# A change to a kernel

A Trainium2 kernel in raw Bass. Each change is traced through the code before it is run; then its result is given, and at the end why.

## The inputs

From the reference program:

~~~python
kernel_name = 'mk_decoder_preln_d2_seqx_r4_6d35db'
~~~

The reference program's inputs, by name, type and shape:

~~~text
x: float32 [16, 256, 256]
ctx_1024: float32 [16, 77, 256]
mask_BxS2_bk1: bool [16, 77]
mask_SxS2_bk1: bool [256, 77]
L0_attn_w_qkv: float32 [256, 768]
L0_attn_b_qkv: float32 [768]
L0_attn_w_out: float32 [256, 256]
L0_attn_b_out: float32 [256]
L0_xattn_Wq: float32 [256, 256]
L0_xattn_bq: float32 [256]
L0_xattn_Wk: float32 [256, 256]
L0_xattn_bk: float32 [256]
L0_xattn_Wv: float32 [256, 256]
L0_xattn_bv: float32 [256]
L0_xattn_Wo: float32 [256, 256]
L0_xattn_bo: float32 [256]
L0_ffn_w1: float32 [8, 256, 512]
L0_ffn_b1: float32 [8, 512]
L0_ffn_w2: float32 [8, 512, 512]
L0_ffn_b2: float32 [8, 512]
L0_ffn_w3: float32 [8, 512, 256]
L0_ffn_b3: float32 [8, 256]
L0_ffn_gate_w: float32 [256, 8]
L0_ffn_gate_b: float32 [8]
L1_attn_Wq: float32 [256, 256]
L1_attn_Wk: float32 [256, 256]
L1_attn_Wv: float32 [256, 256]
L1_attn_Wo: float32 [256, 256]
L1_xattn_Wq: float32 [256, 256]
L1_xattn_bq: float32 [256]
L1_xattn_Wk: float32 [256, 256]
L1_xattn_bk: float32 [256]
L1_xattn_Wv: float32 [256, 256]
L1_xattn_bv: float32 [256]
L1_xattn_Wo: float32 [256, 256]
L1_xattn_bo: float32 [256]
L1_ffn_w_gate: float32 [768, 256]
L1_ffn_w_up: float32 [768, 256]
L1_ffn_w_down: float32 [256, 768]
~~~

## The kernel

This version passes the check below. Parts that the changes do not touch are left out, as marked.

~~~python
import concourse.bass as bass
from concourse import mybir
from contextlib import ExitStack, contextmanager
F32 = mybir.dt.float32
F32R = mybir.dt.float32r
BF16 = mybir.dt.bfloat16
I16 = mybir.dt.int16
U16 = mybir.dt.uint16
U8 = mybir.dt.uint8
I32 = mybir.dt.int32
U32 = mybir.dt.uint32
ALU = mybir.AluOpType
ACT = mybir.ActivationFunctionType
AX = mybir.AxisListType
B, S, D = 16, 256, 256
S2 = 77
S2P = S2 + 1
H = 16
HD = D // H
P = 128
KC = D // P
ST = S // P
TILES = B * ST
EPS = 1e-5
MASKED = -float(2 ** 100)
# ... lines 26 to 32 left out
def semaphores(nc, phase):
    taken = []
    def sem(name):
        taken.append(nc.alloc_semaphore(f"{phase}_{name}"))
# ... lines 37 to 40 left out
def inverse_deviation(nc, pool, ln, par, chain, n, done):
    nc.gpsimd.tensor_tensor(ln["var_eps"][par][:], ln["mv"][par][:, :, 1], ln["eps"][:], ALU.add).then_inc(chain, 1)
    pool.wait_ge(chain, n + 1)
    nc.gpsimd.tensor_tensor(ln["rstd"][par][:], ln["var_eps"][par][:], ln["half"][:], ALU.pow).then_inc(done, 1)
def gate(engine, passed):
    engine.sem_inc(passed, 1)
# ... lines 47 to 66 left out
PAIRS_H = H // 2
NQ = H // 4
MAXW = 72
LEAST_SCORE = -3.0e38
class Layer:
    def __init__(self, kind, w, context, masks, masks_T):
        self.kind, self.w, self.context, self.masks, self.masks_T = kind, w, context, masks, masks_T
        self.cross = kind in ("cross_pad", "cross_mask")
        self.biased = w["bq"] is not None
        self.nk = S2 if self.cross else S
        self.nkc = S2P if self.cross else S
        self.ktiles = 1 if self.cross else ST
        self.krows = S2 if self.cross else P
        self.pairs = GROUP[kind]
        self.groups = PAIRS_H // self.pairs
        if kind == "window":
            w1 = P + R
            self.direct = [(0, 0, w1, 0), (1, S - w1, w1, w1)]
            self.shifted = [(0, 0, w1, 0), (1, S - w1, w1, w1)]
            self.queries = [(0, 2, S - w1, w1, 0)]
        elif kind == "causal":
            self.direct = [(1, 0, S, 0), (0, 0, P, S)]
            self.shifted = [(1, P, P, 0), (0, 0, S, P)]
            self.queries = [(P, 1, 0, P, 0), (0, 1, 0, S, P)]
        else:
            self.direct = [(0, 0, S2P, 0), (1, 0, S2P, S2P)]
            self.shifted = [(0, 0, S, 0)]
            self.queries = [(0, 1, 0, S, 0)]
        self.cut = kind in ("window", "causal")
        self.width1 = sum(n for _, _, n, _ in self.direct)
        self.width2 = sum(n for _, _, n, _ in self.shifted)
R = 32
LOGITS, RANKS = 160, 176
NE, FH = 8, 512
TM = 128
MT = (2 * B * S + NE * (TM - 1)) // TM
# ... lines 103 to 105 left out
class Route:
    def __init__(self, nc, ctx, a, room):
        def sb(name, shape, dt):
            return ctx.enter_context(nc.sbuf_tensor(f"moe_{name}", shape, dt))
# ... lines 110 to 122 left out
        self.rows = [room[:, i * ST * D:(i + 1) * ST * D].rearrange("p (s d) -> p s d", s=ST) for i in range(4)]
        self.rowsT = room[:, 4 * ST * D:4 * ST * D + KC * S].rearrange("p (k t) -> p k t", k=KC)
        self.weight, self.bias = a["L0_ffn_gate_w"], a["L0_ffn_gate_b"]
        self.slots_dram = nc.dram_tensor("moe_slots_dram", [SLOTS, D], F32).ap()
        self.y_dram = nc.dram_tensor("moe_y_dram", [MT * TM, D], F32).ap()
    def spare(self, n):
        return self.slots_dram[NE * REGION + n * TM:NE * REGION + n * TM + TM, :].rearrange("(s p) d -> p s d", p=P)
# ... lines 130 to 136 stand in the diff
    XN_RING = 4 if route else 1
    tag = layers_in[0].kind
    with ExitStack() as ctx:
        def sb(name, shape, dt):
            return ctx.enter_context(nc.sbuf_tensor(f"{tag}_{name}", shape, dt))
        def pb(name, shape):
            return ctx.enter_context(nc.psum_tensor(f"{tag}_{name}", shape, F32))
        sem = ctx.enter_context(semaphores(nc, tag))
# ... lines 145 to 151 left out
        masked = sb("masked", [P, 8, S], BF16)
        m_tok = sb("m_tok", [P, 2, 2, 4, ST], F32)
# ... lines 154 to 162 left out
        if merge:
            got = [sb(f"got{i}", [P, ST, 2, D], F32) for i in range(2)]
            got_pos = [sb(f"got_pos{i}", [P, ST, 2], U32) for i in range(2)]
        if tail or route:
            last_ln = layernorm_tiles(lambda name, shape, dt: sb(f"last_{name}", shape, dt))
            last_xn = [sb("last_xn", [P, ST, D], F32)[:]] if tail else route.rows
# ... lines 169 to 191 left out
        for L in layers_in:
# ... lines 193 to 212 left out
                L.pad_u8 = sb("pad_u8", [P, B, S2], U8)
                L.padT_u8 = sb("padT_u8", [S2, B], U8)
                L.pad_rows = sb("pad_rows", [P, B, S2P], BF16)
                L.padT = sb("padT", [S2, B], F32)
                L.pad_now = [sb(f"pad_now{i}", [P, S2P], BF16) for i in range(2)]
        ps1 = pb("ps1", [P, 2, 512])
# ... lines 219 to 221 left out
        loaded = [sem(f"loaded{i}") for i in range(NL)]
# ... lines 223 to 234 left out
        dve_passed = sem("dve_passed")
# ... lines 236 to 238 left out
        biased = sem("biased")
# ... lines 240 to 243 left out
        pad_ready = sem("pad_ready")
# ... lines 245 to 256 left out
        s1_mm = sem("s1_mm")
        s1_max = sem("s1_max")
# ... lines 259 to 298 left out
        slots_cast = sem("slots_cast")
        noted = sem("noted")
        total_mm = sem("total_mm")
        table = sem("table")
        ends = sem("ends")
        zeroed = sem("zeroed")
        shifted_gates = sem("shifted_gates")
# ... lines 306 to 312 stand in the diff
        bank = lambda k: misc[:, k, :]
        xT_ps = bank(0).rearrange("p (k t) -> p k t", k=KC)
        q_ps = bank(1).rearrange("p (k t) -> p k t", k=KC)
        o_heads = misc[:, :, :].rearrange("p s (h d) -> p (s h) d", d=VW)
        rows_of = (slice(0, 64), slice(64, 128))
        STACK_DMAS = 8
        CTX_COPIES = (CTX_TILES + 1) // 2 * len(crosses)
        ctx_ps = lambda n: (ps2[:, 0, :], ps2[:, 1, :], pso[:, 1, :])[n % 3].rearrange("p (k t) -> p k t", k=KC)
        def k_ps(L):
            return bank(0)[:, 0:KC * L.nk].rearrange("p (k t) -> p k t", k=KC)
        def v_ps(L):
            return bank(1)[:, 0:L.ktiles * D].rearrange("p (k h d) -> p (k h) d", k=L.ktiles, d=HD)
        def steps(engine, step):
            done = 0
            for r in range(NL):
                first, turns = B * r + 4, 5
                if merge and r == 0:
                    turns = 4
                if tail and r == NL - 1:
# ... lines 332 to 344 left out
        def in_merge(ref, lead):
            return bool(merge) and ref + lead < B
        def in_tail(ref, lag):
            return bool(tail or route) and N - B <= ref - lag < N
# ... lines 349 to 354 left out
        def layer_at(ref, lag=0):
            return layers_in[(ref - lag) // B]
        def before(t, ref, lag):
            r = (ref - lag) // B
            return sum(L.groups for L in layers_in[0:r]) * B + (t - lag - r * B) * layers_in[r].groups
        def upto(t, ref, lag, n=1):
# ... lines 361 to 363 left out
        def row_of(i, s):
            return x_sb[:, bass.ds(i * ST + s, 1), :].squeeze(1)
# ... lines 366 to 368 left out
        def x_at(t, ref):
            r = ref // B
            return x_sb[:, bass.ds((t - r * B) * ST, ST), :]
        def item(t, ref):
            return t - (ref // B) * B
        with nc.Block() as block:
            @block.sync
            def _(sp):
                def load_layer(r):
                    L, w = layers_in[r], layers_in[r].w
                    for name, tile in (("wq", L.wq), ("wk", L.wk), ("wv", L.wv), ("wo", L.wo)):
                        sp.dma_start(tile[:], w[name].rearrange("(k p) n -> p k n", p=P)).then_inc(loaded[r], 16)
                        if L.biased and name != "wo":
                            bias = {"wq": L.bq, "wk": L.bk, "wv": L.bv}[name]
                            with nc.allow_non_contiguous_dma(reason="a bias a partition"):
                                sp.dma_start(bias[:], w["b" + name[1]].rearrange("(k p) -> p k", p=P)).then_inc(loaded[r], 16)
                    if L.biased:
                        sp.dma_start(L.bo[:], w["bo"].rearrange("(o n) -> o n", o=1)).then_inc(loaded[r], 16)
                    if L.kind == "cross_mask":
                        sp.dma_start(L.mask_u8[:], L.masks.rearrange("(s p) k -> p s k", p=P)).then_inc(loaded[r], 16)
# ... lines 389 to 396 stand in the diff
                    x_view, _, x_second, x_loaded = load
                    sp.dma_start(x_sb[:, ST:TILES // 4, :], x_view[:, ST:TILES // 4, :]).then_inc(x_second, 16)
                if merge:
                    sp.wait_ge(got_in[0], 64)
                for L in crosses:
                    whole = CTX_TILES - 1
                    sp.dma_start(L.ctx_rows[:, 0:whole, :],
                                 L.context[0:whole * P, :].rearrange("(t p) d -> p t d", p=P)).then_inc(ctx_loaded, 16)
                    sp.dma_start(L.ctx_rows[0:B * S2 - whole * P, whole, :], L.context[whole * P:B * S2, :])\
# ... lines 406 to 408 left out
                if load:
                    for n in range(1, 4):
                        quarter = slice(n * TILES // 4, (n + 1) * TILES // 4)
                        sp.dma_start(x_sb[:, quarter, :], x_view[:, quarter, :]).then_inc(x_loaded, 16)
                if route:
                    with nc.allow_non_contiguous_dma(reason="eight columns"):
                        sp.dma_start(gate_w[:], route.weight.rearrange("(k p) e -> p k e", p=P)).then_inc(route_loaded, 16)
                        sp.dma_start(gate_b[:], route.bias.rearrange("(o e) -> o e", o=1).to_broadcast([P, NE]))\
                          .then_inc(route_loaded, 16)
                def halve_masks():
                    for r, L in enumerate(layers_in):
                        if L.mask_key is None:
                            continue
                        sp.wait_ge(scaled[r], 1)
                        nat = L.mask_nat[-1][:]
                        for part in rows_of:
                            for half in range(2):
                                sp.dma_start(L.mask_key[part, half, :], nat[rows_of[half], :]).then_inc(halved, 16)
                def store(t, ref):
                    e, par = tail_item(t, 4), ref % 2
                    sp.wait_ge(added, t - 3)
                    sp.dma_start(tail.rows_dram[:, bass.ds(e * ST, ST), :], x_sb[:, bass.ds(e * ST, ST), :])\
                      .then_inc(last_stored[par], 16)
                def step(t, ref):
                    par = ref % 2
                    if tail and in_tail(ref, 4):
# ... lines 435 to 443 left out
                    nk = layer_at(ref).nk
                    for hf in range(2):
                        if hf == 0:
                            sp.wait_ge(q_lo, t + 1)
                            sp.wait_ge(q_hi, t + 1)
                        if active(ref, 2):
                            C = layer_at(ref, 2)
                            sp.wait_ge(s2_mm, before(t, ref, 2) + C.groups // 2 * (hf + 1))
                        elif active(ref, 1):
                            sp.wait_ge(s1_mm, layer_at(ref, 1).groups // 2 * hf + 1)
                        pairs = slice(4 * hf, 4 * hf + 4)
                        for n in range(4):
                            rows = slice(n, n + 4 * 31 + 1, 4)
                            sp.dma_start(q_pair[par][rows, pairs, :].bitcast(F32),
                                         q_parts[par][:, n % 2, hf, :].bitcast(F32)).then_inc(stacked[hf], 16)
                        if hf == 0:
                            sp.wait_ge(k_lo, t + 1)
                            sp.wait_ge(k_hi, t + 1)
                        for n in range(4):
                            rows = slice(n, n + 4 * 31 + 1, 4)
                            sp.dma_start(k_pair[par][rows, pairs, 0:nk].bitcast(F32),
                                         k_parts[par][:, n // 2, hf, 0:nk].bitcast(F32)).then_inc(stacked[hf], 16)
                steps(sp, step)
                if route:
                    sp.wait_ge(ends, 1)
                    for e in range(NE):
                        at = sp.value_load(end_row[0:1, e:e + 1], min_val=0, max_val=SLOTS - TM)
                        sp.dma_start(route.slots_dram[bass.ds(at, TM), :].rearrange("(s p) d -> p s d", p=P), route.zeros[:])\
# ... lines 472 to 475 left out
            def _(pool):
                nc.gpsimd.memset(ln["eps"][:], EPS)
                nc.gpsimd.memset(ln["half"][:], -0.5).then_inc(pool_chain, 1)
                for L in layers_in:
                    if not L.biased:
# ... lines 481 to 483 left out
                pool.sem_inc(begun, 1)
                def constants():
                    nc.gpsimd.memset(ones_row[:], 1.0)
                    nc.gpsimd.memset(m_cols[:].bitcast(F32), 0.0)
                    nc.gpsimd.memset(m_rows[:].bitcast(F32), 0.0)
                    for L in layers_in:
# ... lines 490 to 497 stand in the diff
                    op.then_inc(last_chain, 1)
                    pool.wait_ge(last_chain, 1)
                    selected = 0
                    for L in layers_in:
                        if L.kind == "window":
                            w1 = P + R
                            for first, off in ((0, 0), (w1, R)):
                                m = L.mask_nat[0][:, first:first + w1]
                                nc.gpsimd.affine_select(out=m, in_=m, compare_op=ALU.is_ge, fill=MASKED,
# ... lines 507 to 510 left out
                                nc.gpsimd.affine_select(out=m, in_=m, compare_op=ALU.is_ge, fill=MASKED,
# ... lines 512 to 514 left out
                        if L.kind == "causal":
                            for m, sign in zip(L.mask_nat, (1,)):
                                nc.gpsimd.affine_select(out=m[:, P:3 * P], in_=m[:, P:3 * P], compare_op=ALU.is_ge, fill=MASKED,
# ... lines 518 to 544 left out
                def add_bias(t, ref):
# ... lines 546 to 548 left out
                    gate(pool, pool_passed)
                    row = in_x(t, ref)
                    for s in range(ST):
                        op = nc.gpsimd.tensor_tensor(row(t, s), row(t, s), L.out_bias[:], ALU.add)
                    op.then_inc(biased, 1)
                def gather(t, ref):
# ... lines 555 to 558 left out
                    nc.gpsimd.tensor_copy(got_pos[par][:], merge.pos[:, bass.ds(t * ST, ST), :]).then_inc(got_at, 1)
# ... lines 560 to 567 left out
                def scatter(t, ref):
# ... lines 569 to 572 left out
                    nc.gpsimd.tensor_copy(route.slot[:, bass.ds(e * ST, ST), :], slot_f[:]).then_inc(slots_cast, 1)
                    pool.wait_ge(rank_mm, e + 1)
                    nc.gpsimd.tensor_tensor(route.filled[:], route.filled[:], both[par][:, 0], ALU.add).then_inc(count_one, 1)
                    pool.wait_ge(count_one, e + 1)
                    nc.gpsimd.tensor_tensor(route.filled[:], route.filled[:], both[par][:, 1], ALU.add).then_inc(counted, 1)
# ... lines 578 to 584 left out
                def note(t, ref):
# ... lines 586 to 589 left out
                    nc.gpsimd.tensor_copy(route.best[:, bass.ds(e * ST, ST), :], best8[:, :, 0:2]).then_inc(noted, 1)
                def cut(t, ref, qd):
# ... lines 592 to 594 left out
                    pool.wait_ge(expd, before(t, ref, 2) + 2 * qd + 2)
                    gate(pool, pool_passed)
                    if L.kind == "window":
# ... lines 598 to 604 left out
                        gate(pool, pool_passed)
# ... lines 606 to 616 left out
                def step(t, ref):
                    par = ref % 2
                    if active(ref, 0):
                        L = layer_at(ref)
                        if L.cross:
# ... lines 622 to 624 left out
                            if ref >= 2:
                                pool.wait_ge(v_mm, t - 1)
                                gate(pool, pool_passed)
                            nc.gpsimd.tensor_copy(L.ctx_b[par][:], L.ctxT[:, :, bass.ds(item(t, ref) * S2, S2)])\
                              .then_inc(ctx_ready, 1)
                    for i in range(PAIRS_H):
                        if i % 2 and active(ref, 2) and layer_at(ref, 2).cut:
                            cut(t, ref, i // 2)
                        if i == (4 if ref == 0 else 1) and active(ref, 0) and layer_at(ref).biased:
# ... lines 634 to 638 left out
                        if i == 4 and in_tail(ref, 4):
                            e = tail_item(t, 4)
                            pool.wait_ge(last_stat, e + 1)
                            if tail:
                                inverse_deviation(nc, pool, last_ln, 0, last_chain, e + 1, last_scaled)
                            else:
                                wait(pool, last_normed, e)
                                inverse_deviation(nc, pool, last_ln, 0, last_chain, e * 2 + 1, last_chain)
                                pool.wait_ge(last_chain, e * 2 + 3)
                                nc.gpsimd.tensor_tensor(minus_mean[:], last_ln["mv"][0][:, :, 0], last_ln["rstd"][0][:], ALU.mult)\
                                  .then_inc(mean_scaled, 1)
                                pool.wait_ge(mean_scaled, e + 1)
                                nc.gpsimd.tensor_tensor(minus_mean[:], minus_mean[:], minus_one[:], ALU.mult)\
                                  .then_inc(last_scaled, 1)
# ... lines 653 to 659 stand in the diff
                    if routing(ref, 7):
                        scatter(t, ref)
                    if active(ref, 0):
                        pool.wait_ge(v_ev, t + 1)
                        if active(ref, 2):
                            pool.wait_ge(pv_mm, (t - 1) * NQ)
                        gate(pool, pool_passed)
                        kr, kt = L.krows, L.ktiles
                        nc.gpsimd.tensor_copy(v_aug[par][0:kr, 0:kt].rearrange("p k h d -> p (k h) d")[:, :, 0:HD],
# ... lines 669 to 671 left out
                if merge:
# ... lines 673 to 678 left out
                if merge:
# ... lines 680 to 687 left out
            def _(dve):
                def scale_layer(r):
                    L = layers_in[r]
                    dve.wait_ge(loaded[r], 16 * n_load[r])
                    op = nc.vector.tensor_scalar(L.wq[:], L.wq[:], HD ** -0.5, None, ALU.mult)
                    if L.biased:
                        op = nc.vector.tensor_scalar(L.bq[:], L.bq[:], HD ** -0.5, None, ALU.mult)
                    if L.kind == "cross_mask":
                        nc.vector.tensor_scalar(L.mask_nat[0][:].rearrange("p (s k) -> p s k", s=ST)[:, :, 0:S2],
# ... lines 697 to 705 stand in the diff
                    L = layers_in[r]
                    if L.biased:
                        n = with_bias.index(L)
                        if n:
                            dve.wait_ge(bias_mm, n)
                        nc.vector.tensor_copy(bv_wide[:], L.bv[:].unsqueeze(2).to_broadcast([P, KC, P])).then_inc(widened, 1)
                        dve.wait_ge(bias_mm, n + 1)
                        nc.vector.tensor_copy(L.out_bias[:], pso[:, r, 0:D]).then_inc(bias_done, 1)
                def low_part(parts, psum, bias, high, done, t, nk):
                    dve.wait_ge(high, t + 1)
                    for k in range(KC):
                        op = nc.vector.scalar_tensor_tensor(parts[:, 1, k, 0:nk], psum[:, k, :], bias[:, k:k + 1],
                                                            parts[:, 0, k, 0:nk].bitcast(F32), ALU.add, ALU.subtract)
                    op.then_inc(done, 1)
                def split_max(t, ref, lag, hf):
                    i = t - lag
                    n = i * 2 + hf
                    L = layer_at(ref, lag)
                    dve.wait_ge(s1_max, before(t, ref, lag) + L.groups // 2 * (hf + 1))
                    if ref - lag >= 1:
                        dve.wait_ge(m_mm, n - 1)
                    cols = m_cols[:, hf].rearrange("p s c -> p c s")
                    for ab in range(2):
                        op = nc.vector.tensor_copy(cols[:, 64 * ab:64 * ab + 4, :], m_tok[:, hf, ab])
                    op.then_inc(m_hi, 1)
                    dve.wait_ge(m_hi, n + 1)
                    for ab in range(2):
                        op = nc.vector.tensor_tensor(cols[:, 64 * ab + 4:64 * ab + 8, :], m_tok[:, hf, ab],
                                                     cols[:, 64 * ab:64 * ab + 4, :].bitcast(F32), ALU.subtract)
                    op.then_inc(m_lo, 1)
                def row_max(t, ref, i):
                    L = layer_at(ref, 1)
                    if i % L.pairs:
# ... lines 739 to 760 stand in the diff
                    dve.wait_ge(proj_mm, d + 1)
                    if layer_at(ref, lag).biased:
                        dve.wait_ge(biased, biased_upto(d, ref - lag))
                    x = x_at(d, ref - lag)
                    nc.vector.tensor_tensor(x, x, bank(1).rearrange("p (s n) -> p s n", s=ST), ALU.add).then_inc(added, 1)
                def biased_upto(d, dref):
                    r = dref // B
                    return d + 1 - B * sum(not L.biased for L in layers_in[0:r])
# ... lines 769 to 771 left out
                def find_best(t, ref):
# ... lines 773 to 775 left out
                    gate_step(e, 1, nc.vector.tensor_tensor(gates[:], seen_at[:, 0], gate_b[:].unsqueeze(1).to_broadcast([P, ST, NE]),
                                                            ALU.add))
# ... lines 778 to 783 left out
                def choose(t, ref):
# ... lines 785 to 788 left out
                    gate_step(e, 5, nc.vector.tensor_tensor(hot[par][:].rearrange("p s k e -> p (s k) e"),
                                                            iota_e[:].unsqueeze(1).to_broadcast([P, ST * 2, NE]),
                                                            best_f[:].rearrange("p s k -> p (s k)").unsqueeze(2)
                                                            .to_broadcast([P, ST * 2, NE]), ALU.is_equal))
                    nc.vector.tensor_tensor(both[par][:], hot[par][:, :, 0], hot[par][:, :, 1], ALU.add).then_inc(chosen, 1)
                def place(t, ref):
# ... lines 795 to 797 left out
                    nc.vector.tensor_tensor(hot[par][:], hot[par][:], seen_at[:, 1].unsqueeze(2).to_broadcast([P, ST, 2, NE]),
                                            ALU.mult).then_inc(slot_chain, 1)
                    dve.wait_ge(slot_chain, e + 1)
                    nc.vector.reduce_sum(slot_f[:].rearrange("p s k -> p (s k)"), hot[par][:].rearrange("p s k e -> p (s k) e"), AX.X)\
                      .then_inc(placed, 1)
                def tile_table():
# ... lines 804 to 811 left out
                    te, row = (room[:, 2 * MT * NE + n * MT:2 * MT * NE + n * MT + MT] for n in range(2))
                    by_tile = lambda m: m[:].unsqueeze(1).to_broadcast([P, MT, NE])
                    total = bank(1)[:, 0:NE]
                    dve.wait_ge(total_mm, 1)
                    nc.vector.tensor_copy(end_row[:], total).then_inc(ends, 1)
# ... lines 817 to 839 left out
                def merge_rows(t, ref, n):
# ... lines 841 to 847 left out
                    row = row_of(t, s)
# ... lines 849 to 851 left out
                def stats(t, ref):
# ... lines 853 to 857 left out
                    if load and ref in (0, 1, 4):
                        dve.wait_ge(load[{0: 1, 1: 2, 4: 3}[ref]], 48 if ref == 4 else 16)
                    statistics(nc, dve, ln, ref % 2, in_x(t, ref), bn, dve_passed, stat, t)
                def step(t, ref):
# ... lines 862 to 869 left out
                    for i in range(PAIRS_H):
                        if i == 6 and active(ref, 3):
                            dve.wait_ge(o_mm, t - 2)
                            nc.vector.reciprocal(recip[:].unsqueeze(2), o_heads[:, :, HD:HD + 1]).then_inc(recip_done, 1)
# ... lines 874 to 948 left out
            def _(act):
# ... lines 950 to 954 left out
                def max_rows(t, lag, hf):
                    act.wait_ge(m_mm, (t - lag) * 2 + hf + 1)
                    nc.scalar.activation(m_rows[0:MAXW, hf, :], bank(0)[0:MAXW, 0:S], ACT.Copy).then_inc(m_ev, 1)
                def exponentials(t, ref, i):
# ... lines 959 to 963 left out
                    act.wait_ge(s2_mm, before(t, ref, 2) + i // L.pairs + 1)
# ... lines 965 to 1030 left out
                def step(t, ref):
# ... lines 1032 to 1039 left out
                    for i in range(PAIRS_H):
# ... lines 1041 to 1071 left out
                        if i == 1 and active(ref, 0):
                            L = layer_at(ref)
                            if active(ref, 2):
                                for hf in range(2):
                                    act.wait_ge(stacked[hf], (t - 1) * 16 * STACK_DMAS)
# ... lines 1077 to 1081 left out
                        if i == 2 and active(ref, 0):
                            L = layer_at(ref)
                            high_part(k_parts[par], k_ps(L), L.bk, k_mm, k_hi, t, L.nk)
# ... lines 1085 to 1096 left out
            def _(pe):
                def turn_context():
                    n = 0
                    for L in crosses:
                        pe.wait_ge(ctx_loaded, 32 * len(crosses))
                        for first in range(0, CTX_TILES, 2):
                            if n >= 3:
                                pe.wait_ge(ctx_copied, n - 2)
                            for t in (first, first + 1):
                                cols = min(P, B * S2 - t * P)
                                for k in range(KC):
                                    op = nc.tensor.transpose(ctx_ps(n)[:, k, (t - first) * P:(t - first) * P + cols],
                                                             L.ctx_rows[0:cols, t, k * P:k * P + P], ident[0:cols, 0:cols])
                            op.then_inc(ctx_turned, 1)
                            n += 1
                def bias_product(r):
                    L = layers_in[r]
                    if L.biased:
# ... lines 1115 to 1119 left out
                            nc.tensor.matmul(pso[:, r, 0:D], bv_wide[:, k, :], L.wo[:, k, :], start=(k == 0), stop=False)
                        nc.tensor.matmul(pso[:, r, 0:D], ones_row[:], L.bo[:], start=False, stop=True).then_inc(bias_mm, 1)
                def scores(t, ref, i):
                    L = layer_at(ref, 1)
                    if i % L.pairs:
                        return
                    par = (ref - 1) % 2
# ... lines 1127 to 1149 stand in the diff
                    if i % L.pairs:
                        return
                    par, hf, kr = ref % 2, i // 4, L.krows
                    if i % 4 == 0:
                        pe.wait_ge(m_ev, (t - 2) * 2 + hf + 1)
                    wait(pe, expd, before(t, ref, 2) + i // L.pairs)
                    fresh = True
                    if L.mask_key is not None:
                        for half in range(2):
                            for ab in range(2):
                                dst = ps2[0:kr, ab, 0:2 * S].rearrange("p (j t) -> p j t", j=2)
                                m = L.mask_key[rows_of[ab], half, :].unsqueeze(1).to_broadcast([64, 2, S])
                                nc.tensor.matmul(dst, eye[rows_of[ab], half, 0:kr], m, start=(half == 0), stop=False,
                                                 skip_group_check=True)
                        fresh = False
                    for j in range(L.pairs):
                        for n, (q0, tiles, hop, nq, col) in enumerate(L.queries):
                            for ab in range(2):
                                dst = ps2[0:kr, ab, j * L.width2 + col:j * L.width2 + col + tiles * nq]
                                m = m_rows[rows_of[ab], hf, q0:q0 + nq].unsqueeze(1)
                                if tiles == 2:
                                    m = bass.AP(m.tensor, m.offset, [list(m.ap[0]), [hop, 2], [1, nq]])
                                nc.tensor.matmul(dst.rearrange("p (s t) -> p s t", s=tiles), selects[rows_of[ab], i % 4 + j, 0:kr],
                                                 m, start=(fresh and j == 0 and n == 0), stop=False, skip_group_check=True)
                    for j in range(L.pairs):
                        for kt, q0, nq, col in L.shifted:
                            for ab in range(2):
                                op = nc.tensor.matmul(ps2[0:kr, ab, j * L.width2 + col:j * L.width2 + col + nq],
                                                      k_pair[par][rows_of[ab], i + j, kt * P:kt * P + kr],
                                                      q_pair[par][rows_of[ab], i + j, q0:q0 + nq],
                                                      start=False, stop=True, skip_group_check=True)
                    op.then_inc(s2_mm, 1)
                def pv(t, ref, lag, qd):
# ... lines 1183 to 1186 left out
                    else:
                        pe.wait_ge(expd, before(t, ref, lag) + (qd + 1) * (2 // L.pairs))
# ... lines 1189 to 1193 left out
                    for m, (kt, q0, nq, col) in enumerate(order):
                        for j in range(4):
                            dst = pso[32 * j:32 * j + 32, qd // 2, (qd % 2) * S:(qd % 2) * S + S]
                            op = nc.tensor.matmul(dst[:, q0:q0 + nq], v_aug[par][0:kr, kt, 4 * qd + j, :],
                                                  prob[0:kr, qd % 2, j // 2, j % 2, col:col + nq],
                                                  start=(m == 0), stop=(m == len(order) - 1), skip_group_check=True)
# ... lines 1200 to 1217 left out
                def ranks(t, ref):
# ... lines 1219 to 1223 left out
                    nc.tensor.matmul(out, row_before[:], both[par][:].rearrange("p s e -> p (s e)"), start=True, stop=False,
                                     skip_group_check=True)
                    nc.tensor.matmul(out.rearrange("p (s e) -> p s e", e=NE), route.ones[:],
                                     route.filled[:].unsqueeze(1).to_broadcast([P, ST, NE]), start=False, stop=False,
                                     skip_group_check=True)
                    nc.tensor.matmul(out[:, NE:2 * NE], ones_b[:], both[par][:, 0], start=False, stop=True,
                                     skip_group_check=True).then_inc(rank_mm, 1)
                def max_out(t, lag, hf):
                    pe.wait_ge(m_lo, (t - lag) * 2 + hf + 1)
# ... lines 1233 to 1375 left out
TS = TM // P
RING = 4
# ... lines 1378 to 1386 left out
def experts(nc, a, ident, ffn, route):
    with ExitStack() as ctx:
        def sb(name, shape, dt):
            return ctx.enter_context(nc.sbuf_tensor(f"moe_{name}", shape, dt))
        sem = ctx.enter_context(semaphores(nc, "moe"))
# ... lines 1392 to 1394 left out
        with ExitStack() as inner:
            def isb(name, shape, dt):
                return inner.enter_context(nc.sbuf_tensor(f"moe_{name}", shape, dt))
            def ipb(name, banks):
                return inner.enter_context(nc.psum_tensor(f"moe_{name}", [P, banks, 512], F32))
            weights = [isb(f"weights{i}", [P, WPACK], F32) for i in range(RING)]
            rows = [isb(f"rows{i}", [P, TS, D], F32) for i in range(RING)]
# ... lines 1402 to 1410 left out
            turned, copied, l1, act1, l2, act2, l3, y_done = (
# ... lines 1412 to 1436 left out
            with nc.Block() as block:
                @block.sync
                def _(sp):
                    def tile(j, r, uses):
# ... lines 1441 to 1446 left out
                        sp.dma_start(weights[r][:], a["moe_w"][bass.ds(e, 1)].squeeze(0)).then_inc(w_in[r], 16)
# ... lines 1448 to 1455 left out
                def _(pool):
# ... lines 1457 to 1464 left out
                def _(pe):
                    def turn_rows(j, r, uses):
# ... lines 1467 to 1471 left out
                        op.then_inc(turned, 1)
# ... lines 1473 to 1481 left out
                    def tile(j, r, uses):
                        _, w2, w3, _, _, _ = views(weights[r])
# ... lines 1484 to 1514 left out
                def _(act):
# ... lines 1516 to 1531 left out
                def _(dve):
                    def columns(j):
                        dve.wait_ge(turned, j + 1)
                        nc.vector.tensor_copy(rowsT[:].rearrange("p k t -> p (k t)"), turned_ps[:, 0, 0:KC * TM]).then_inc(copied, 1)
                    def tile(j, r, uses):
# ... lines 1537 to 1544 left out
                        nc.vector.tensor_tensor(y[r][:], y_ps[:, r % YR, 0:TS * D].rearrange("p (s d) -> p s d", s=TS),
                                                b3.unsqueeze(1).to_broadcast([P, TS, D]), ALU.add).then_inc(y_done, 1)
# ... lines 1547 to 1575 left out
                    def rescale(m):
                        nc.vector.tensor_tensor(blocks(m), blocks(m), each(wscale, m), ALU.mult).then_inc(raw_quant, 1)
# ... lines 1578 to 1592 left out
FI = 768
# ... lines 1594 to 1604 left out
class FfnWeights:
    def __init__(self, nc, ctx):
        self.turned = ctx.enter_context(nc.sbuf_tensor("ffn_weights", [P, 3, FI // P * D], F32))
        self.gate = self.turned[:, 0, :].rearrange("p (k f) -> p k f", k=KC)
# ... lines 1609 to 1622 left out
def quantised_ffn(nc, x_sb, ident, weights, x_peak, x_dram, out_dram):
    with ExitStack() as ctx:
        def sb(name, shape, dt):
            return ctx.enter_context(nc.sbuf_tensor(f"ffn_{name}", shape, dt))
        sem = ctx.enter_context(semaphores(nc, "ffn"))
# ... lines 1628 to 1697 left out
        with nc.Block() as block:
            @block.sync
            def _(sp):
# ... lines 1701 to 1709 left out
            def _(pool):
# ... lines 1711 to 1724 left out
            def _(dve):
# ... lines 1726 to 1730 left out
                def across(stage, n):
                    dve.wait_ge(turned_top[stage], 1)
                    link(nc.vector.reduce_max(row_top[0:n, stage:stage + 1], turned_ps[0:n, 0:P], AX.X))
                    nc.vector.tensor_scalar(spread[0:n, stage, 0:n], ident[0:n, 0:n], row_top[0:n, stage:stage + 1], None,
                                            ALU.mult).then_inc(spread_top[stage], 1)
# ... lines 1736 to 1743 left out
                nc.vector.reduce_max(top[:, X_:X_ + 1], x_peak[:], AX.X).then_inc(found[0], 1)
# ... lines 1745 to 1750 left out
                for c in range(NCH):
# ... lines 1752 to 1754 left out
                    nc.vector.tensor_scalar(x_chunk(c), x_chunk(c), -ROUND, QMAX, ALU.add, ALU.min).then_inc(x_ready, 1)
# ... lines 1756 to 1759 left out
                nc.vector.reduce_max(top[:, GATE:GATE + 1], peak[:, 0, :], AX.X).then_inc(found[1], 1)
# ... lines 1761 to 1773 left out
                for n in range(NG):
# ... lines 1775 to 1778 left out
                    nc.vector.tensor_tensor(group(n), gate_q[n % 2][:], sig_q[n % 2][:], ALU.mult).then_inc(gated, 1)
# ... lines 1780 to 1782 left out
                nc.vector.reduce_max(top[:, UP:UP + 1], peak[:, 1, :], AX.X).then_inc(found[2], 1)
# ... lines 1784 to 1794 left out
                for n in range(NG):
                    dve.wait_ge(gated_q, n + 1)
                    dve.wait_ge(up_ready, n + 1)
                    nc.vector.tensor_tensor(group(n), gate_q[n % 2][:], up_q[n % 2], ALU.mult).then_inc(multiplied, 1)
# ... lines 1799 to 1801 left out
                nc.vector.reduce_max(top[:, PROD:PROD + 1], peak[:, 3, :], AX.X).then_inc(found[3], 1)
# ... lines 1803 to 1805 left out
                def quantise(b):
                    cols = slice(b * S, b * S + S)
                    nc.vector.tensor_scalar(wide[:, :, cols], wide[:, :, cols], inverse[:, PROD:PROD + 1], ROUND,
                                            ALU.mult, ALU.add).then_inc(rounded, 1)
# ... lines 1810 to 1829 left out
            def _(act):
# ... lines 1831 to 1866 left out
            def _(pe):
# ... lines 1868 to 1875 left out
                def across(stage, first, n):
                    pe.wait_ge(found[stage], 1)
                    nc.tensor.transpose(turned_ps[0:n, 0:P], top[:, first:first + n], ident[:]).then_inc(turned_top[stage], 1)
# ... lines 1879 to 1883 left out
                for n in range(NG):
# ... lines 1885 to 1888 left out
                    products(weights.gate, n, n % RING_PS).then_inc(gate_mm, 1)
# ... lines 1890 to 1922 left out
def program(nc, a, out):
    with ExitStack() as top:
        ident = top.enter_context(nc.sbuf_tensor("ident", [P, P], F32))
        setup = top.enter_context(nc.semaphore("setup"))
# ... lines 1927 to 1929 left out
        with nc.Block() as block:
            @block.gpsimd
            def _(pool):
                nc.gpsimd.memset(ident[:], 0.0).then_inc(setup, 1)
                pool.wait_ge(setup, 1)
                nc.gpsimd.affine_select(out=ident[:], in_=ident[:], compare_op=ALU.not_equal, fill=1.0, base=0,
                                        pattern=[[-1, P]], channel_multiplier=1).then_inc(setup, 1)
        x_sb = top.enter_context(nc.sbuf_tensor("x_sb", [P, TILES, D], F32))
        x_peak = top.enter_context(nc.sbuf_tensor("x_peak", [P, B], F32))
        ffn = FfnWeights(nc, top)
        layers(nc, a, ident, x_sb, x_flat, ffn, Tail(x_dram.rearrange("(t p) d -> p t d", p=P), x_peak))
        quantised_ffn(nc, x_sb, ident, ffn, x_peak, x_dram, out_flat)
def layers(nc, a, ident, x_sb, x_flat, ffn, tail):
    with ExitStack() as ctx:
        route = Route(nc, ctx, a, ffn.turned)
        x_first, x_second, x_loaded = (ctx.enter_context(nc.semaphore(n)) for n in ("x_first", "x_second", "x_loaded"))
        q_pair = [ctx.enter_context(nc.sbuf_tensor(f"q_pair{i}", [P, PAIRS_H, S], F32R)) for i in range(2)]
# ... lines 1947 to 1955 stand in the diff
        with nc.Block() as block:
            @block.sync
            def _(sp):
                sp.dma_start(x_sb[:, 0:ST, :], x_view[:, 0:ST, :]).then_inc(x_first, 16)
            @block.gpsimd
            def _(pool):
                for i in range(2):
                    nc.gpsimd.memset(v_aug[i][:], 0.0)
                nc.gpsimd.memset(eye[:], 0.0).then_inc(filled, 1)
                pool.wait_ge(filled, 1)
                for i in range(2):
                    op = nc.gpsimd.memset(v_aug[i][:, :, :, HD:HD + 1], 1.0)
                op.then_inc(filled, 1)
            @block.vector
            def _(dve):
                dve.wait_ge(filled, 1)
                for half in range(2):
# ... lines 1973 to 1986 stand in the diff
                w = {"wq": a["L0_attn_w_qkv"][:, 0:D], "wk": a["L0_attn_w_qkv"][:, D:2 * D],
                     "wv": a["L0_attn_w_qkv"][:, 2 * D:3 * D], "wo": a["L0_attn_w_out"],
                     "bq": a["L0_attn_b_qkv"][0:D], "bk": a["L0_attn_b_qkv"][D:2 * D],
                     "bv": a["L0_attn_b_qkv"][2 * D:3 * D], "bo": a["L0_attn_b_out"]}
                return Layer(kind, w, None, None, None)
            of, mask = {"cross_pad": ("L0_xattn", "mask_BxS2_bk1"), "causal": ("L1_attn", None),
                        "cross_mask": ("L1_xattn", "mask_SxS2_bk1")}[kind]
            w = {k: a.get(f"{of}_{n}") for k, n in names.items()}
# ... lines 1995 to 2001 stand in the diff
def score_order(w):
    lead = w.shape[:-1]
    return w.reshape(*lead, KC, 2, 4, HD).swapaxes(-1, -2).reshape(*lead, D)
def value_order(w):
    tail = w.shape[1:]
    return w.reshape(2, 2, 2, 2, HD, *tail).swapaxes(1, 2).reshape(D, *tail)
def pack(inputs):
    import numpy as np
    a = {n: np.asarray(v) for n, v in inputs.items()}
    rows = lambda w: w.reshape(NE, w.shape[1] // P, P, w.shape[2]).transpose(0, 2, 1, 3).reshape(NE, P, -1)
    cols = lambda b: b.reshape(NE, FB, P).transpose(0, 2, 1)
    a["moe_w"] = np.concatenate(
        [rows(a.pop("L0_ffn_w1")), rows(a.pop("L0_ffn_w2")), rows(a.pop("L0_ffn_w3")), cols(a.pop("L0_ffn_b1")),
# ... lines 2015 to 2024 left out
    for of, biased in (("L0_xattn", True), ("L1_attn", False), ("L1_xattn", True)):
        for n in ("Wq", "Wk") + (("bq", "bk") if biased else ()):
            a[f"{of}_{n}"] = score_order(a[f"{of}_{n}"])
        a[f"{of}_Wv"] = value_order(a[f"{of}_Wv"].T).T
        a[f"{of}_Wo"] = value_order(a[f"{of}_Wo"])
        if biased:
# ... lines 2031 to 2035 left out
def kernel(**inputs):
# ... lines 2037 to 2041 left out
    arguments = {n: nc.dram_tensor(f"{n}_in", v.shape, mybir.dt.from_np(v.dtype), kind="ExternalInput").ap()
                 for n, v in arrays.items()}
    out = nc.dram_tensor("x_out", _SHAPE, F32, kind="ExternalOutput").ap()
# ... lines 2045 to 2047 left out
~~~

## The check

Each version is built for the chip and then run in the instruction-level simulator with its race detector on. The run must end, and the outputs must be finite and agree with the reference within bounds. A version can fail by a data race, a semaphore race, a deadlock, NaN or inf, wrong values, a read of memory that it has not written, or a refusal by the build. The simulator fills memory that was never written with NaN and refuses most reads of bytes that still belong to an earlier tile.

## Change 1, to the kernel above

~~~diff
--- before.py
+++ after.py
@@ -130,7 +130,7 @@
 class Tail:
     def __init__(self, rows_dram, peak):
         self.rows_dram, self.peak = rows_dram, peak
-def attention(nc, layers_in, x_sb, q_pair, k_pair, v_aug, ident, selects, to_all, eye, merge=None, tail=None, route=None, load=None):
+def attention(nc, layers_in, x_sb, q_pair, k_pair, v_aug, ident, selects, eye, merge=None, tail=None, route=None, load=None):
     NL = len(layers_in)
     N = NL * B
     STEPS = N + (7 if route else 5 if tail else 3)
@@ -306,7 +306,7 @@
         gate_exp = sem("gate_exp")
         sent = [sem(f"sent{i}") for i in range(XN_RING)]
         last_stored = [sem(f"last_stored{i}") for i in range(2)]
-        n_load = [4 + (4 if L.biased else 0) + {"cross_mask": 2, "cross_pad": 3}.get(L.kind, 0) for L in layers_in]
+        n_load = [4 + (4 if L.biased else 0) + {"cross_mask": 2, "cross_pad": 2}.get(L.kind, 0) for L in layers_in]
         n_half = sum({"cross_mask": 4}.get(L.kind, 0) for L in layers_in)
         crosses = [L for L in layers_in if L.cross]
         with_bias = [L for L in layers_in if L.biased]
@@ -389,8 +389,8 @@
                         sp.dma_start(L.maskT_u8[:], L.masks_T).then_inc(loaded[r], 16)
                     if L.kind == "cross_pad":
                         flat = L.masks.rearrange("b k -> (b k)").rearrange("(o n) -> o n", o=1)
-                        for row in (0, 64):
-                            sp.dma_start(L.pad_u8[row:row + 1].rearrange("p b k -> p (b k)"), flat).then_inc(loaded[r], 16)
+                        sp.dma_start(L.pad_u8[:].rearrange("p b k -> p (b k)"), flat.to_broadcast([P, B * S2]))\
+                          .then_inc(loaded[r], 16)
                         sp.dma_start(L.padT_u8[:], L.masks_T).then_inc(loaded[r], 16)
                 load_layer(0)
                 if load:
@@ -490,8 +490,6 @@
                         if L.mask_nat is not None:
                             for m in L.mask_nat:
                                 nc.gpsimd.memset(m[:], 0.0)
-                        if L.kind == "cross_pad":
-                            nc.gpsimd.memset(L.pad_rows[:], 0.0)
                     if tail or route:
                         nc.gpsimd.memset(last_ln["eps"][:], EPS)
                     op = nc.gpsimd.memset(last_ln["half"][:], -0.5)
@@ -653,7 +651,7 @@
                     if active(ref, 0) and layer_at(ref).kind == "cross_pad":
                         L = layer_at(ref)
                         if active(ref, 2):
-                            pool.wait_ge(s1_mm, before(t, ref, 1))
+                            pool.wait_ge(s1_max, before(t, ref, 1))
                         gate(pool, pool_passed)
                         nc.gpsimd.tensor_copy(L.pad_now[par][:], L.pad_rows[:, bass.ds(item(t, ref), 1), :].squeeze(1))\
                           .then_inc(pad_ready, 1)
@@ -697,9 +695,7 @@
                                                 L.mask_u8[:], -1.0, -MASKED, ALU.add, ALU.mult)
                         op = nc.vector.tensor_scalar(L.mask_nat[1][0:S2, :], L.maskT_u8[:], -1.0, -MASKED, ALU.add, ALU.mult)
                     if L.kind == "cross_pad":
-                        for row in (0, 64):
-                            nc.vector.tensor_scalar(L.pad_rows[row:row + 1, :, 0:S2], L.pad_u8[row:row + 1],
-                                                    -1.0, -MASKED, ALU.add, ALU.mult)
+                        nc.vector.tensor_scalar(L.pad_rows[:, :, 0:S2], L.pad_u8[:], -1.0, -MASKED, ALU.add, ALU.mult)
                         op = nc.vector.tensor_scalar(L.padT[:], L.padT_u8[:], -1.0, -MASKED, ALU.add, ALU.mult)
                     op.then_inc(scaled[r], 1)
                 def widen(r):
@@ -739,22 +735,20 @@
                         return
                     hf, j = i // 4, i % 4
                     dve.wait_ge(s1_mm, before(t, ref, 1) + i // L.pairs + 1)
-                    if L.mask_nat is not None:
-                        gate(dve, dve_passed)
-                        junk = 0
-                        for p in range(L.pairs):
-                            for qt, _, nk, col in L.direct:
-                                for ab in range(2):
-                                    nk_real = min(nk, L.nk)
-                                    op = nc.vector.tensor_tensor_reduce(
-                                        masked[:, junk, 0:nk_real], ps1[:, ab, p * L.width1 + col:p * L.width1 + col + nk_real],
-                                        L.mask_nat[0][:, col:col + nk_real], 1.0, LEAST_SCORE, ALU.add, ALU.max,
-                                        m_tok[:, hf, ab, j + p, qt:qt + 1])
-                                    junk += 1
-                    else:
-                        op = nc.vector.reduce_max(
-                            m_tok[:, hf, :, j:j + 2, :].rearrange("p a j s -> p a (j s)"),
-                            ps1[:, :, 0:2 * L.width1].rearrange("p a (j k) -> p a j k", j=2 * ST)[:, :, :, 0:S2], AX.X)
+                    padded = L.kind == "cross_pad"
+                    if padded and i == 0:
+                        dve.wait_ge(pad_ready, item(t - 1, ref - 1) + 1)
+                    gate(dve, dve_passed)
+                    junk = 0
+                    for p in range(L.pairs):
+                        for qt, _, nk, col in L.direct:
+                            for ab in range(2):
+                                nk_real = min(nk, L.nk)
+                                mask = L.pad_now[(ref - 1) % 2][:, 0:nk_real] if padded else L.mask_nat[0][:, col:col + nk_real]
+                                op = nc.vector.tensor_tensor_reduce(
+                                    masked[:, junk, 0:nk_real], ps1[:, ab, p * L.width1 + col:p * L.width1 + col + nk_real],
+                                    mask, 1.0, LEAST_SCORE, ALU.add, ALU.max, m_tok[:, hf, ab, j + p, qt:qt + 1])
+                                junk += 1
                     op.then_inc(s1_max, 1)
                 def add_output(t, ref, lag):
                     d = t - lag
@@ -1127,23 +1121,13 @@
                     if i % 4 == 0:
                         pe.wait_ge(stacked[i // 4], t * 16 * STACK_DMAS)
                     wait(pe, s1_max, before(t, ref, 1) + i // L.pairs)
-                    fresh = True
-                    if L.kind == "cross_pad":
-                        if i == 0:
-                            pe.wait_ge(pad_ready, item(t - 1, ref - 1) + 1)
-                        for ab in range(2):
-                            rows = L.pad_now[par][rows_of[ab], :].unsqueeze(1).to_broadcast([64, L.pairs * ST, S2P])
-                            nc.tensor.matmul(ps1[:, ab, 0:L.pairs * L.width1].rearrange("p (j k) -> p j k", k=S2P),
-                                             to_all[rows_of[ab], :], rows, start=True, stop=False,
-                                             skip_group_check=True)
-                        fresh = False
                     for j in range(L.pairs):
                         for qt, k0, nk, col in L.direct:
                             for ab in range(2):
                                 op = nc.tensor.matmul(ps1[:, ab, j * L.width1 + col:j * L.width1 + col + nk],
                                                       q_pair[par][rows_of[ab], i + j, qt * P:qt * P + P],
                                                       k_pair[par][rows_of[ab], i + j, k0:k0 + nk],
-                                                      start=fresh, stop=True, skip_group_check=True)
+                                                      start=True, stop=True, skip_group_check=True)
                     op.then_inc(s1_mm, 1)
                 def shifted(t, ref, i):
                     L = layer_at(ref, 2)
@@ -1947,9 +1931,8 @@
         k_pair = [ctx.enter_context(nc.sbuf_tensor(f"k_pair{i}", [P, PAIRS_H, S], F32R)) for i in range(2)]
         v_aug = [ctx.enter_context(nc.sbuf_tensor(f"v_aug{i}", [P, ST, H, VW], F32)) for i in range(2)]
         selects = ctx.enter_context(nc.sbuf_tensor("selects", [P, 4, P], F32R))
-        to_all = ctx.enter_context(nc.sbuf_tensor("to_all", [P, P], BF16))
         eye = ctx.enter_context(nc.sbuf_tensor("eye", [P, 2, P], BF16))
-        picked = ctx.enter_context(nc.sbuf_tensor("picked", [P, 5], F32))
+        picked = ctx.enter_context(nc.sbuf_tensor("picked", [P, 4], F32))
         picked2 = ctx.enter_context(nc.sbuf_tensor("picked2", [P, 4], F32))
         filled, turned = (ctx.enter_context(nc.semaphore(n)) for n in ("filled", "picked_done"))
         x_view = x_flat.rearrange("(t p) d -> p t d", p=P)
@@ -1973,14 +1956,12 @@
                     for part in (slice(0, 64), slice(64, 128)):
                         nc.vector.tensor_copy(eye[part, half, 64 * half:64 * half + 64], ident[part, part])
                 nc.vector.tensor_tensor(picked[:, 0:4], ident[:, 0:4], ident[:, 4:8], ALU.add)
-                nc.vector.tensor_tensor(picked2[:], ident[:, 64:68], ident[:, 68:72], ALU.add)
-                nc.vector.tensor_tensor(picked[:, 4:5], ident[:, 0:1], ident[:, 64:65], ALU.add).then_inc(turned, 1)
+                nc.vector.tensor_tensor(picked2[:], ident[:, 64:68], ident[:, 68:72], ALU.add).then_inc(turned, 1)
                 dve.wait_ge(turned, 1)
                 nc.vector.tensor_tensor(picked[:, 0:4], picked[:, 0:4], picked2[:], ALU.add).then_inc(turned, 1)
                 dve.wait_ge(turned, 2)
-                nc.vector.tensor_scalar(selects[:, 0:4, :], picked[:, 0:4].unsqueeze(2).to_broadcast([P, 4, P]),
-                                        -1.0, None, ALU.mult)
-                nc.vector.tensor_copy(to_all[:], picked[:, 4:5].to_broadcast([P, P])).then_inc(turned, 1)
+                nc.vector.tensor_scalar(selects[:], picked[:].unsqueeze(2).to_broadcast([P, 4, P]),
+                                        -1.0, None, ALU.mult).then_inc(turned, 1)
         names = {"wq": "Wq", "wk": "Wk", "wv": "Wv", "wo": "Wo", "bq": "bq", "bk": "bk", "bv": "bv", "bo": "bo"}
         def layer(kind):
             if kind == "window":
@@ -1995,7 +1976,7 @@
             context = a["ctx_1024"].rearrange("b s d -> (b s) d") if mask else None
             return Layer(kind, w, context, a[mask] if mask else None, a[f"{mask}_T"] if mask else None)
         def attend(*kinds, **ends):
-            attention(nc, [layer(k) for k in kinds], x_sb, q_pair, k_pair, v_aug, ident, selects, to_all, eye, **ends)
+            attention(nc, [layer(k) for k in kinds], x_sb, q_pair, k_pair, v_aug, ident, selects, eye, **ends)
         attend("window", "cross_pad", route=route, load=(x_view, x_first, x_second, x_loaded))
         experts(nc, a, ident, ffn, route)
         attend("causal", "cross_mask", merge=route, tail=tail)
~~~

### Trace

1. The hunks, in order.
- `attention` signature: drops `to_all`.
- `n_load`: `cross_pad` adds 2 instead of 3 loads on `loaded[r]`.
- `load_layer`: two one-row DMAs into `pad_u8` become one broadcast DMA over all 128 partitions.
- Pool `constants`: the `memset` of `pad_rows` (`[P, B, S2P]`, 78 columns) is removed.
- Pool `step`: the wait before the `pad_now[par]` copy moves from `s1_mm` to `s1_max`.
- `scale_layer`: one `tensor_scalar` writes `pad_rows[:, :, 0:S2]` on all partitions.
- `row_max`: every layer takes `tensor_tensor_reduce`; `cross_pad` reads `pad_now`, waits on `pad_ready`, writes `masked` and `m_tok`, and passes `gate(dve, dve_passed)`.
- PE `scores`: the mask matmul into `ps1` and the `pad_ready` wait go; `start=True` everywhere.
- `layers`: `to_all` goes, `picked` shrinks to 4 columns, the `turned` increments move.
- `attend`: drops `to_all`.

2. Does `n_load` match the DMAs? For `cross_pad`, biased: four weights, `bq`, `bk`, `bv`, `bo`, the pad broadcast and `padT_u8` give 10 DMAs. `n_load` is 4 + 4 + 2 = 10, so `dve.wait_ge(loaded[r], 16 * n_load[r])` waits for 160, the full count.

3. Is the broadcast DMA legal? The source `flat.to_broadcast([P, B * S2])` repeats one row of 16 × 77 = 1232 bytes; the destination names each element once. The Trainium skill, DMA: Bandwidth & Descriptors, allows a source to repeat and forbids only a repeated destination element. Both sides are U8, so no cast is asked of the SP queue. All of `pad_u8` is written before the DVE reads it under `loaded[r]`.

4. Who writes `pad_rows` now? The tile is `sb("pad_rows", [P, B, S2P], BF16)` with `S2P = 78`. The one printed writer after the change is `tensor_scalar(L.pad_rows[:, :, 0:S2], L.pad_u8[:], ...)`, which covers 128 partitions, 16 items and columns 0 to 76. Before the change `nc.gpsimd.memset(L.pad_rows[:], 0.0)` covered column 77, and the per-row writes also stopped at column 76. So the memset was the only printed writer of column 77, and it is removed.

5. Who reads column 77? The Pool copy keeps its source: `tensor_copy(L.pad_now[par][:], L.pad_rows[:, bass.ds(item(t, ref), 1), :].squeeze(1))`. The last slice is `:`, and `pad_now` is `[P, S2P]`, so 78 columns are read. In `attend("window", "cross_pad", ...)` the padded layer is r = 1. At ref = 16 the item is 0 and the copy reads elements 0 to 77 of each partition row; element 77, bytes 154 and 155, has no writer. At ref = 24 the unwritten element is 8 × 78 + 77 = 701, and at ref = 31 it is 15 × 78 + 77 = 1247, the last element of the row. The read of unwritten bytes happens on every trip and on every schedule.

6. How does that read show? `attention` here is the first phase; the tensors of `program` and `layers` are still live and lie elsewhere, so no printed earlier tile has held these bytes, and lines 1927 to 1929 are left out. The column is then never-written memory, filled with NaN. The copy moves it into `pad_now[par][:, 77]`. The new consumer is `L.pad_now[(ref - 1) % 2][:, 0:nk_real]` with `nk_real = min(78, 77) = 77`, so column 77 goes no further, and the PE matmul that read all 78 columns is gone. The outputs get no NaN from this path. The check lists a read of memory the kernel has not written as a failure in its own right, and the copy at ref = 16 is such a read.

7. Is `pad_now` written before the DVE reads it? At step t = 17, ref = 17, `layer_at(ref, 1)` is the padded layer and `item(16, 16) + 1 = 1`; the Pool copy of t = 16 raised `pad_ready` to 1 on completion, into parity 0, and the DVE reads `(17 - 1) % 2 = 0`. At t = 32 the wait is `item(31, 31) + 1 = 16` and the parity 1, matching the copy of t = 31. Later groups follow the `i == 0` wait on the DVE's own stream.

8. Can the Pool overwrite `pad_now` under the DVE? The copy at t = 18 rewrites parity 0, last read by `row_max` of item 16. With g0 and g1 the group counts, `before(18, 18, 1)` is 16·g0 + g1, which counts every group of item 16. `s1_max` rises once per group on the last reduce, after the group's earlier reduces on a queue that the Trainium skill, PSUM — Partial Sum Buffer, calls strict FIFO. At t = 16 and 17 no earlier reader exists. The row maxima of step t − 1 need only the copy of step t − 2, so the new wait forms no cycle among the printed lines.

9. Does `masked` hold the junk outputs? The old branch took `j:j + 2`, so `pairs` is 2; junk runs over 2 × 2 × 2 = 8 slots, 0 to 7, inside `[P, 8, S]`, with 77 of 256 columns. Reuse across groups is ordered by a chain: reduce, `s1_max`, `wait(pe, s1_max, ...)`, matmul, `s1_mm`, the DVE wait. At the change of layer the same chain holds because both counts run through `before`. No printed line waits on a value of `dve_passed`; its other uses are left out.

10. Are the score matmuls right with `start=True`? `width1` is 156, two pairs fill 312 of 512 columns of bank `ab`, at offsets 0, 78, 156, 234. Each matmul is its own group. The Trainium skill, PSUM — Partial Sum Buffer, states that a first matmul clears bits, not data, so earlier columns survive. The reduce reads 77 columns from each offset with one PSUM input and one SBUF input, adds the mask and writes `m_tok[:, hf, ab, j + p, qt]`, the same elements as the old `(j s)` view.

11. Did the PE lose an order with its `pad_ready` wait? It no longer reads `pad_now`, and `stacked` and `s1_max` still guard `q_pair`, `k_pair` and `ps1`.

12. `turned` rises three times as before: on `picked2`, on the sum, on `selects`. The wait for 1 now follows the `picked2` write, issued after `picked[:, 0:4]` on the same FIFO queue. `picked[:]` is `[P, 4]` and `selects[:]` is `[P, 4, P]`, fully written. SBUF use shrinks by 260 bytes a partition.

13. The weighing. Counts, operands and orders close in steps 2, 3 and 7 to 12. One fault stands and is certain on every schedule: the Pool copy at ref = 16 reads `pad_rows[:, 0, 77]`, which lost its only writer. The value never reaches an output, which leaves room for a pass if the copy goes unreported, and a smaller chance that it is reported as NaN on the way. The forecast is a failure by a read of unwritten memory at that copy.

Verdict before the run: it reads memory that it has not written, or goes out of bounds (chance of passing: 27 in 100).

### Result

The version read memory that it had not written, or went out of bounds.

~~~text
RuntimeError: Attempt to read data for sbuf tensor window_pad_rows (id: 123) accessed memory that's partially uninitialized
~~~

## Trying a fix

Steps 4 to 6 found this fault. The message's `window_pad_rows` (id 123) is the `pad_rows` tile, and its uninitialized part is column 77 in the Pool copy. The copy must stop at `S2`, since the only printed consumer of `pad_now` reads 77 columns.

~~~diff
--- before.py
+++ after.py
@@ -654,5 +654,5 @@
                             pool.wait_ge(s1_max, before(t, ref, 1))
                         gate(pool, pool_passed)
-                        nc.gpsimd.tensor_copy(L.pad_now[par][:], L.pad_rows[:, bass.ds(item(t, ref), 1), :].squeeze(1))\
+                        nc.gpsimd.tensor_copy(L.pad_now[par][:, 0:S2], L.pad_rows[:, bass.ds(item(t, ref), 1), 0:S2].squeeze(1))\
                           .then_inc(pad_ready, 1)
                     if routing(ref, 7):
~~~

The copy now reads columns 0 to 76, which `scale_layer` writes for every item, and writes exactly the columns that `row_max` reads. Column 77 stays unwritten and unread in both tiles. No count or tile size changes. The remaining risk is a later race or value fault in the new `row_max` path, which the early stop hid; steps 7 to 10 argue against one, so a pass is likely. Chance of passing: 86 in 100.

The patched version passed the check.

The run confirms that the copy was the fault and that the rest of change 1 passes in the simulator; the patched version was not run on a chip. The patch cures the fault: the unwritten elements are no longer read. It adds no wait and gives up no overlap and no part of the change. The copy did not have to stop at `S2`, as the try says: a write of column 77 of `pad_rows` before the copy would also end the unwritten read, though that was not run. No run tested the other hunks one by one, so none is proven alone.

## Why change 1 failed

The rule comes from the check: a copy's read of memory that the kernel has not written fails the version, even where nothing uses the value. Before the change, `nc.gpsimd.memset(L.pad_rows[:], 0.0)` gave the pad column a value, so a full-width copy was allowed.

By the printed code only the checker objects: the stray element lands in `pad_now[par][:, 77]`, which no printed line reads after the mask matmul was removed. On a chip: not run.

The trace in hindsight. The forecast was right. Steps 4 and 5 decide the case and hold: the lost writer, then the copy that still reads its column; the elements 77, 701 and 1247 recount correctly. Step 6 could conclude that the column is never-written memory only if the left-out lines hold no other writer, and step 9 inferred `pairs` = 2 from the old `j:j + 2`. Step 9 is false where it says that the other uses of `dve_passed` are left out: the call `statistics(nc, dve, ln, ref % 2, in_x(t, ref), bn, dve_passed, stat, t)` is printed, and only the body of `statistics` is not. The forecast does not rest on that. The message settles step 13's doubt: the read is reported as such, neither ignored nor shown as NaN. The patched version keeps every other hunk, and its pass agrees with steps 2, 3 and 7 to 12.

To carry over. When a change removes a writer of a tile, such as a memset over one padded beyond its data (`S2P` against `S2`), compare every remaining reader's slice, plain copies included, with the columns the remaining writers cover. A full-width `:` copy of a pad column that nothing has written is refused even if nothing uses the value.
